# A change to a kernel

A Trainium2 kernel in raw Bass. Each change is traced through the code before it is run; then its result is given, and at the end why.

## The inputs

From the reference program:

~~~python
kernel_name = 'mk_flamingo_gated_d4_seqx_r4_60af94'
~~~

The reference program's inputs, by name, type and shape:

~~~text
x: float32 [8, 256, 256]
ctx_1024: float32 [8, 256, 256]
mask_Bx1xSxS2_bf0: bool [8, 1, 256, 256]
mask_Bx1xS2_ik1: int32 [8, 1, 256]
g_xattn: float32 [4]
g_ffn: float32 [4]
L0_xattn_Wq: float32 [256, 256]
L0_xattn_bq: float32 [256]
L0_xattn_Wk: float32 [256, 256]
L0_xattn_bk: float32 [256]
L0_xattn_Wv: float32 [256, 256]
L0_xattn_bv: float32 [256]
L0_xattn_Wo: float32 [256, 256]
L0_xattn_bo: float32 [256]
L0_ffn_Wg: float32 [256, 8]
L0_ffn_W1: float32 [8, 256, 1024]
L0_ffn_b1: float32 [8, 1024]
L0_ffn_W2: float32 [8, 1024, 256]
L0_ffn_b2: float32 [8, 256]
L0_ffn_Ws1: float32 [256, 1024]
L0_ffn_bs1: float32 [1024]
L0_ffn_Ws2: float32 [1024, 256]
L0_ffn_bs2: float32 [256]
L1_xattn_Wv: float32 [16, 16]
L1_xattn_Wk: float32 [16, 16]
L1_xattn_Wq: float32 [16, 16]
L1_xattn_Wo: float32 [256, 256]
L1_xattn_bo: float32 [256]
L1_ffn_W1: float32 [4, 256, 1024]
L1_ffn_b1: float32 [4, 1024]
L1_ffn_W2: float32 [4, 1024, 256]
L1_ffn_b2: float32 [4, 256]
L1_ffn_Wg: float32 [256, 4]
L1_ffn_bg: float32 [4]
L2_xattn_wq_w: float32 [256, 256]
L2_xattn_wq_b: float32 [256]
L2_xattn_wk_w: float32 [256, 256]
L2_xattn_wk_b: float32 [256]
L2_xattn_wv_w: float32 [256, 256]
L2_xattn_wv_b: float32 [256]
L2_xattn_wo_w: float32 [256, 256]
L2_xattn_wo_b: float32 [256]
L2_xattn_ln_g: float32 [256]
L2_xattn_ln_b: float32 [256]
L2_ffn_q_node_w: float32 [15, 256]
L2_ffn_q_node_b: float32 [15]
L2_ffn_q_w1: float32 [16, 256, 64]
L2_ffn_q_b1: float32 [16, 64]
L2_ffn_q_w2: float32 [16, 64, 256]
L2_ffn_q_b2: float32 [16, 256]
L2_ffn_k_node_w: float32 [15, 256]
L2_ffn_k_node_b: float32 [15]
L2_ffn_k_w1: float32 [16, 256, 64]
L2_ffn_k_b1: float32 [16, 64]
L2_ffn_k_w2: float32 [16, 64, 256]
L2_ffn_k_b2: float32 [16, 256]
L2_ffn_v_node_w: float32 [15, 256]
L2_ffn_v_node_b: float32 [15]
L2_ffn_v_w1: float32 [16, 256, 64]
L2_ffn_v_b1: float32 [16, 64]
L2_ffn_v_w2: float32 [16, 64, 256]
L2_ffn_v_b2: float32 [16, 256]
L3_xattn_Wq: float32 [256, 256]
L3_xattn_bq: float32 [256]
L3_xattn_Wk: float32 [256, 256]
L3_xattn_bk: float32 [256]
L3_xattn_Wv: float32 [256, 256]
L3_xattn_bv: float32 [256]
L3_xattn_Wo: float32 [256, 256]
L3_xattn_bo: float32 [256]
L3_xattn_g0: float32 [256]
L3_xattn_beta0: float32 [256]
L3_ffn_router_w: float32 [8, 256]
L3_ffn_router_b: float32 [8]
L3_ffn_w1: float32 [8, 256, 1024]
L3_ffn_b1: float32 [8, 1024]
L3_ffn_w2: float32 [8, 1024, 256]
L3_ffn_b2: float32 [8, 256]
L3_ffn_gamma: float32 [256]
L3_ffn_beta: float32 [256]
~~~

## The kernel

This version passes the check below. Parts that the changes do not touch are left out, as marked.

~~~python
from contextlib import ExitStack
import concourse.bass as bass
from concourse import mybir
P = 128
NBATCH, SEQ, D = 8, 256, 256
T = NBATCH * SEQ
NT = T // P
BLK = 512
NB = T // BLK
KD = D // P
H, HD = 16, 16
GH = P // HD
F = 1024
NF = F // P
E0, E1 = 9, 4
NLEAF, LEAFW, DEPTH, TREES = 16, 64, 4, 3
# ... lines 17 to 19 left out
BIG = 1.0e30
ALU = mybir.AluOpType
ACT = mybir.ActivationFunctionType
AXX = mybir.AxisListType.X
# ... lines 24 to 28 left out
ds = bass.ds
# ... lines 30 to 34 left out
    ROWS[_name] = (sum(n for _, n in ROWS.values()), _n)
NCOLS = sum(n for _, n in COLS.values())
# ... lines 37 to 52 stand in the diff
T_CHOSEN, T_PLACED, T_STEPS = 12, 35, 38
def wait(eng, sem, value):
    if not isinstance(value, int) or value > 0:
        eng.wait_ge(sem, value)
def decoder_kernel(nc, a, out):
    ctx = ExitStack()
    with ctx:
# ... lines 60 to 68 left out
        def psem(name):
            phase_sems.append(nc.alloc_semaphore(name=name))
            return phase_sems[-1]
# ... lines 72 to 76 left out
        xnT = sb("xnT", [P, KD, T])
        ctxT = sb("ctxT", [P, KD, T])
        wbuf = sb("wbuf", [P, 3, 4096])
        hbuf = sb("hbuf", [P, 4096])
        vbuf = sb("vbuf", [P, 4096])
# ... lines 82 to 90 left out
        xs = sb("xs", [P, 2, D])
        ts = sb("ts", [P, 2, D])
# ... lines 93 to 108 left out
        ident = sb("ident", [P, P])
# ... lines 110 to 114 left out
        rank = sb("rank", [P, E0 - 1])
        logit = sb("logit", [P, NT, E0 - 1])
        rt = sb("rt", [P, 3, NT, E0 - 1])
# ... lines 118 to 120 left out
        step_exp = sb("step_exp", [P, TREES * TSTEPS], I32)
# ... lines 122 to 129 left out
        ps = ctx.enter_context(nc.psum_tensor("ps", [P, 8, 512], F32))
# ... lines 131 to 134 left out
        w1 = [wbuf[:, s, 0:2048].rearrange("p (k f) -> p k f", k=KD) for s in range(3)]
        w2 = [wbuf[:, s, 2048:4096].rearrange("p (f d) -> p f d", f=NF) for s in range(3)]
# ... lines 137 to 170 left out
        class Norm:
            LINKS = 7
            def __init__(self, name, per, w=2):
                self.per, self.w = per, w
                self.link = psem(name + "_link")
                self.rstd = psem(name + "_rstd")
                self.centred = psem(name + "_centred")
# ... lines 178 to 229 left out
        def transpose_pair(pe, bank, src):
            for k in range(KD):
                for t in range(2):
                    ins = pe.transpose(ps[:, bank, k * SEQ + t * P:k * SEQ + (t + 1) * P], src[:, t, k * P:(k + 1) * P], ident[:, :])
            return ins
# ... lines 235 to 237 left out
        def phase_setup():
            cst = psem("cst")
# ... lines 240 to 245 left out
            xs4 = hbuf[:, 3072:4096].rearrange("p (t d) -> p t d", t=4)
            ctx_rows = a["ctx"].rearrange("(t p) d -> p t d", p=P)
            with nc.Block() as block:
# ... lines 249 to 266 left out
                def _(pool):
# ... lines 268 to 279 left out
                    zeros = rt[:, 0, :, :].rearrange("p a b -> p (a b)")
# ... lines 281 to 312 left out
                def _(pe):
                    pe.wait_ge(cst, 4)
                    with pe.Fori(0, NB) as blk:
                        for u in range(2):
                            pe.wait_ge(nrm.link, nrm.done(blk, 0))
                            wait(pe, kept[2 * u], blk)
                            transpose_pair(pe, 2 * u, xs4[:, 2 * u:2 * u + 2, :]).then_inc(turned, 1)
                            pe.wait_ge(ctx_in[u], blk * 16 + 16)
                            wait(pe, kept[2 * u + 1], blk)
                            transpose_pair(pe, 2 * u + 1, prob[:, u].rearrange("p a b s -> p (a b) s")).then_inc(turned, 1)
        def phase_heads(l, sync_tail):
# ... lines 324 to 346 left out
            link = psem(n + "link")
# ... lines 348 to 350 left out
            kmb = [hbuf[:, i * 2048:(i + 1) * 2048].rearrange("p (e g s) -> p e g s", e=2, g=KD) for i in range(2)]
            va = [vbuf[:, i * 1024:(i + 1) * 1024].rearrange("p (t h c) -> p t h c", t=2, h=H) for i in range(2)]
            PT = wbuf[:, 1:3, :].rearrange("p a (b h s) -> p (a b) h s", h=2, s=SEQ)
# ... lines 354 to 361 stand in the diff
                b, rest = divmod(unit - AT[kind], UNITS)
                if rest or not 0 <= b < NBATCH or (kind in ("K0", "K1", "Q0", "Q1") and b % 2):
# ... lines 364 to 398 left out
            with nc.Block() as block:
# ... lines 400 to 403 left out
                def _(pool):
# ... lines 405 to 425 left out
                    def below_diagonal(b, k):
                        g, kt, p = st_tile(k)
# ... lines 428 to 459 left out
                def _(act):
                    def keep_keys(b, m):
# ... lines 462 to 465 left out
                        bias = col("L0_bk", m) if l == 0 else 0.0
                        act.activation(kT[:, m, :], ps[:, a_bank(f"K{m}", b), :], ACT.Identity, bias=bias).then_inc(a_free, 1)
                    def keep_queries(b, m):
                        blk = b // 2
                        act.wait_ge(a_full, a_no[f"Q{m}", b] + 1)
                        bias = col("L0_bq", m) if l == 0 else 0.0
# ... lines 472 to 782 left out
            h_full = psem(n + "h_full")
            h_in = psem(n + "h_in")
# ... lines 785 to 789 left out
            g_full = psem(n + "g_full")
            g_in = psem(n + "g_in")
# ... lines 792 to 799 left out
            link = psem(n + "link")
            tabled = psem(n + "tabled")
            expw = psem(n + "expw")
            cst = psem(n + "cst")
            sent = psem(n + "sent")
# ... lines 805 to 810 left out
            t_full = psem(n + "t_full")
# ... lines 812 to 824 left out
            second = nc.alloc_sbuf_tensor_at(f"{n}second", [P, n_exp, NF * D], F32, offset=places["wbuf"] + 2 * 4 * 4096)
# ... lines 826 to 829 left out
            def hidden(f):
                return ps[:, f % 4, 0:FINE]
# ... lines 832 to 834 left out
            def ring(eng, step):
                for s in range(2 * FIRST):
                    step(s, s % 2, s // 2, False)
                with eng.Fori(FIRST, pairs) as i:
                    for v in range(2):
                        step(i * 2 + v, v, i, False)
                step(steps - 1, 0, pairs, True)
# ... lines 842 to 856 left out
                    def step(ins):
                        count[0] += 1
                        ins.then_inc(link, 1)
                        dve.wait_ge(link, count[0])
# ... lines 861 to 981 left out
                    def ring_step(s, v, k, last):
                        dve.wait_ge(y_full[v], k + 1)
                        dve.wait_ge(y_st[v], k * 16)
                        dve.wait_ge(ld_b[v], k * 32 + 32)
                        dve.tensor_tensor(y_sb[v], ps[:, 4 + v, 0:D], b2_sb[:, v, :], ALU.add).then_inc(y_out[v], 1)
# ... lines 987 to 1117 left out
                    def rows_in(s):
                        act.wait_ge(g_full, s + 1)
                        act.activation(xgT, ps[:, 6, 0:KD * FINE].rearrange("p (k t) -> p k t", k=KD), ACT.Identity).then_inc(g_in, 1)
                    def ring_step(s, v, k, last):
                        act.wait_ge(ld_b[v], k * 32 + 32)
                        for f in range(NF):
                            act.wait_ge(h_full, (s + lead) * NF + (f + 1))
                            act.activation(hs[:, f, :], hidden(f), func, bias=b1_sb[:, v, f:f + 1]).then_inc(h_in, 1)
                        if not last:
                            rows_in(s + 1)
# ... lines 1128 to 1213 left out
                    def rows_T(v, k):
                        pe.wait_ge(ld_g[v], k * 16 + 16)
                        for kk in range(KD):
                            ins = pe.transpose(ps[:, 6, kk * FINE:(kk + 1) * FINE], xg_sb[v][:, kk * P:(kk + 1) * P], ident[:, :])
                        ins.then_inc(g_full, 1)
# ... lines 1219 to 1282 left out
            h_full = psem(n + "h_full")
            h_in = psem(n + "h_in")
# ... lines 1285 to 1287 left out
            g_full = psem(n + "g_full")
            g_in = psem(n + "g_in")
# ... lines 1290 to 1297 left out
            link = psem(n + "link")
            tabled = psem(n + "tabled")
            cst = psem(n + "cst")
            sent = psem(n + "sent")
# ... lines 1302 to 1306 left out
            t_full = psem(n + "t_full")
# ... lines 1308 to 1323 left out
            def hidden(f):
                return ps[:, f % 4, 0:FINE]
# ... lines 1326 to 1328 left out
            def ring(eng, step):
                for s in range(2 * FIRST):
                    step(s, s % 2, s // 2, False)
                with eng.Fori(FIRST, pairs) as i:
                    for v in range(2):
                        step(i * 2 + v, v, i, False)
                step(steps - 1, 0, pairs, True)
# ... lines 1336 to 1350 left out
                    def step(ins):
                        count[0] += 1
                        ins.then_inc(link, 1)
                        dve.wait_ge(link, count[0])
# ... lines 1355 to 1441 left out
                    def ring_step(s, v, k, last):
                        dve.wait_ge(y_full[v], k + 1)
                        dve.wait_ge(y_st[v], k * 16)
                        dve.wait_ge(ld_b[v], k * 32 + 32)
                        dve.tensor_tensor(y_sb[v], ps[:, 4 + v, 0:D], b2_sb[:, v, :], ALU.add).then_inc(y_out[v], 1)
# ... lines 1447 to 1547 left out
                    def rows_in(s):
                        act.wait_ge(g_full, s + 1)
                        act.activation(xgT, ps[:, 6, 0:KD * FINE].rearrange("p (k t) -> p k t", k=KD), ACT.Identity).then_inc(g_in, 1)
                    def ring_step(s, v, k, last):
                        act.wait_ge(ld_b[v], k * 32 + 32)
                        for f in range(NF):
                            act.wait_ge(h_full, s * NF + (f + 1))
                            act.activation(hs[:, f, :], hidden(f), func, bias=b1_sb[:, v, f:f + 1]).then_inc(h_in, 1)
                        if not last:
                            rows_in(s + 1)
# ... lines 1558 to 1618 left out
                    def rows_T(v, k):
                        pe.wait_ge(ld_g[v], k * 16 + 16)
                        for kk in range(KD):
                            ins = pe.transpose(ps[:, 6, kk * FINE:(kk + 1) * FINE], xg_sb[v][:, kk * P:(kk + 1) * P], ident[:, :])
                        ins.then_inc(g_full, 1)
# ... lines 1624 to 1795 left out
        class Single:
            def __init__(self, n):
                self.s_full = psem(n + "s_full")
                self.maxed = psem(n + "maxed")
                self.e_in = psem(n + "e_in")
                self.p_full = psem(n + "p_full")
                self.p_in = psem(n + "p_in")
# ... lines 1803 to 1817 left out
            def exps(self, act, blk, from_psum):
                for u in range(2):
                    for qt in range(2):
# ... lines 1821 to 1823 left out
                        act.activation(dst, src, ACT.Exp, bias=negmax[:, u, qt, 0:1], accum_out=rowsum[:, u, qt, 0:1]).then_inc(self.e_in, 1)
            def turned(self, act, blk):
                for u in range(2):
                    act.wait_ge(self.p_full, blk * 2 + (u + 1))
                    act.activation(probT[:, u].rearrange("p a b -> p (a b)"), ps[:, 6 + u, :], ACT.Identity).then_inc(self.p_in, 1)
# ... lines 1829 to 1836 stand in the diff
            counted = psem(n + "counted")
            cst = psem(n + "cst")
            r_full = psem(n + "r_full")
            r_in = psem(n + "r_in")
            ld_leafm = psem(n + "ld_leafm")
# ... lines 1842 to 1857 stand in the diff
            t_in = psem(n + "t_in")
            o_full = psem(n + "o_full")
            o_in = psem(n + "o_in")
            rg = psem(n + "rg")
# ... lines 1862 to 1868 stand in the diff
                return hbuf[:, o:o + w]
            decs, chA, chB = (hb(i * LT * NLEAF, LT * NLEAF).rearrange("p (t l) -> p t l", l=NLEAF) for i in range(3))
            o = 3 * LT * NLEAF
            chosen, s1, s2, tmp = (hb(o + i * LT * NPAIR, LT * NPAIR) for i in range(4))
            o += 4 * LT * NPAIR
            pq, pn, pa, pb = (hb(o + i * PT, PT) for i in range(4))
            flags = hb(o + 4 * PT, 2 * LT).rearrange("p (t f) -> p t f", f=2)
            upper, ones = oT[:, 0, 0:P], oT[:, 0, P:2 * P]
# ... lines 1877 to 1910 stand in the diff
                    count = [0]
                    def step(ins):
# ... lines 1913 to 1918 stand in the diff
                    nb = small[:, E1:].unsqueeze(1).broadcast_to([P, NT // 2, TREES * NODES])
# ... lines 1920 to 1932 left out
                    first, second = src[:, :, 0::2], src[:, :, 1::2]
                    by_tree = lambda x, e: x.rearrange("p (t e) -> p t e", e=e)
                    step(dve.tensor_tensor(by_tree(chosen, NPAIR), first, second, ALU.add))
                    assert count[0] == T_CHOSEN, count[0]
                    step(dve.tensor_reduce(flags[:, :, 0], first, AXX, ALU.add))
# ... lines 1938 to 1945 stand in the diff
                    step(dve.tensor_copy(s1, total))
                    src, dst, sh = s1, s2, 1
                    while sh < NT:
                        dve.tensor_copy(by_tile(dst)[:, 0:sh, :], by_tile(src)[:, 0:sh, :])
                        step(dve.tensor_tensor(by_tile(dst)[:, sh:, :], by_tile(src)[:, sh:, :], by_tile(src)[:, 0:NT - sh, :], ALU.add))
                        src, dst, sh = dst, src, 2 * sh
# ... lines 1952 to 1960 stand in the diff
                        dve.tensor_copy(by_tree(dst, NPAIR)[:, :, 0:sh], by_tree(src, NPAIR)[:, :, 0:sh])
                        step(dve.tensor_tensor(by_tree(dst, NPAIR)[:, :, sh:], by_tree(src, NPAIR)[:, :, sh:], by_tree(src, NPAIR)[:, :, 0:NPAIR - sh], ALU.add))
# ... lines 1963 to 1965 left out
                    step(dve.tensor_tensor(by_tile(place), by_tile(place), pq.unsqueeze(1).broadcast_to([P, NT, PT]), ALU.add))
                    step(dve.tensor_tensor(tmp, chosen, place, ALU.mult))
# ... lines 1968 to 1996 stand in the diff
                            for qt in range(2):
                                dve.wait_ge(at.s_full, blk * 4 + (2 * u + qt + 1))
                                dve.tensor_reduce(negmax[:, u, qt, 0:1], ps[:, 2 * u + qt, 0:SEQ], AXX, ALU.max, negate=True).then_inc(at.maxed, 1)
# ... lines 2000 to 2014 left out
                        wait(dve, n_full, blk * 2)
# ... lines 2016 to 2071 stand in the diff
                    pool.wait_ge(link, T_PLACED)
                    pool.wait_ge(zeroed, 48)
                    for r in range(TREES):
                        for t in range(NT):
                            pool.indirect_dma_start(a[f"xt{r}"], bass.IndirectOffsetOnAxis(rowt[:, t * TREES + r:t * TREES + r + 1], 0),
                                                    x_row(t), None).then_inc(sent[r], 16)
# ... lines 2078 to 2117 stand in the diff
                                act.wait_ge(t_full, blk * 4 + (2 * i + u + 1))
                                act.activation(dst[:, :, u * SEQ:(u + 1) * SEQ], ps[:, 2 * i + u, :].rearrange("p (k t) -> p k t", k=KD),
                                               ACT.Identity, scale=(1.0 if i else D ** -0.5)).then_inc(t_in, 1)
# ... lines 2121 to 2126 left out
                def _(pe):
# ... lines 2128 to 2134 left out
                    for j in range(NT // 2):
                        wait(pe, r_in, max(0, j - 3))
# ... lines 2137 to 2140 left out
                        ins.then_inc(r_full, 1)
                    pe.wait_ge(link, T_CHOSEN)
# ... lines 2143 to 2187 stand in the diff
                        at.turn(pe, blk)
                        pe.wait_ge(got_v[blk], 64)
                        wait(pe, o_in, blk * 2)
                        for u in range(2):
                            pe.wait_ge(at.p_in, blk * 2 + (u + 1))
# ... lines 2193 to 2199 stand in the diff
                    norm_T(NB - 1)
        def phase_padded(sync_tail):
# ... lines 2202 to 2236 left out
            with nc.Block() as block:
                @block.sync
                def _(sp):
                    sp.dma_start(padi, a["pad"].unsqueeze(0).broadcast_to([P, T])).then_inc(ld_pad, 16)
# ... lines 2241 to 2310 left out
                def _(dve):
# ... lines 2312 to 2319 left out
                    def mask(blk):
                        for u in range(2):
                            sc = prob[:, u, :, 1, :]
                            pm, pa = (x[:, blk * BLK + u * SEQ:blk * BLK + (u + 1) * SEQ].unsqueeze(1).broadcast_to([P, 2, SEQ]) for x in (padm, pada))
                            done = (blk * 2 + u) * 2
# ... lines 2325 to 2330 left out
                    def outputs(blk):
                        for u in range(2):
                            dve.wait_ge(e_in, blk * 2 + (u + 1))
                            dve.reciprocal(rinv[:, u, :, 0], rowsum[:, u, :, 0]).then_inc(inv, 1)
                            dve.wait_ge(inv, blk * 2 + (u + 1))
                            dve.wait_ge(o_full, blk * 2 + (u + 1))
                            for t in range(2):
                                ins = dve.scalar_tensor_tensor(ts4[:, 2 * u + t, :], ps[:, 2 + u, t * D:(t + 1) * D], rinv[:, u, t, 0:1],
                                                               rowsA[:, 1, :], ALU.mult, ALU.add)
                            ins.then_inc(o_in, 1)
                        dve.wait_ge(o_in, blk * 2 + 2)
# ... lines 2342 to 2460 left out
        def phase_last():
# ... lines 2462 to 2470 left out
            h_full, h_in = psem(n + "h_full"), psem(n + "h_in")
            y_full, y_in = psem(n + "y_full"), psem(n + "y_in")
# ... lines 2473 to 2475 left out
            with nc.Block() as block:
# ... lines 2477 to 2548 left out
                def _(pe):
                    with pe.Fori(0, NB) as blk:
# ... lines 2551 to 2560 left out
                        for u in range(2):
# ... lines 2562 to 2569 left out
                            ins.then_inc(y_full, 1)
        LAST_LOAD = (0, 2)
        def during_attn0(sp):
            zero = rt[:, :, :, :].rearrange("p a b c -> p (a b c)")[:, 0:ROW]
            for r in range(TREES):
                sp.dma_start(a[f"xt{r}"].rearrange("(n p) d -> p n d", p=P),
                             zero.unsqueeze(1).broadcast_to([P, TSTEPS * SUB // P, ROW])).then_inc(zeroed, 16)
# ... lines 2577 to 2605 left out
        phase_last()
def tree_records(v):
# ... lines 2608 to 2629 stand in the diff
    from concourse.bass_utils import run_bass_kernel_spmd
    v = {k: np.asarray(x) for k, x in inputs.items()}
    def colsof(x, n):
        return x.reshape(n, P).T
    arrays = {
# ... lines 2635 to 2641 left out
        "rep": np.stack([np.tile(v[f"L1_xattn_{w}"].T, (GH, 1)) for w in ("Wq", "Wk", "Wv")], axis=1),
# ... lines 2643 to 2672 left out
    for r in range(TREES):
        a[f"xt{r}"] = nc.dram_tensor(f"tree{r}_rows", (TSTEPS * SUB, ROW), F32).ap()
        a[f"yt{r}"] = nc.dram_tensor(f"tree{r}_outputs", (TSTEPS * SUB, D), F32).ap()
    a["yg"] = nc.dram_tensor("expert_outputs", (XROWS, D), F32).ap()
# ... lines 2677 to 2679 left out
~~~

## The check

Each version is built for the chip and then run in the instruction-level simulator with its race detector on. The run must end, and the outputs must be finite and agree with the reference within bounds. A version can fail by a data race, a semaphore race, a deadlock, NaN or inf, wrong values, a read of memory that it has not written, or a refusal by the build. The simulator fills memory that was never written with NaN and refuses most reads of bytes that still belong to an earlier tile. The race detector takes semaphore waits and drains, with what follows from them, as order. Queue order serves between TensorE's matmuls and transposes, except in the row-tile case below; on another engine it does not order a compute instruction's write after an earlier compute instruction's read, whatever the distance. It also counts as data races, when nothing orders them, two engines on one PSUM bank and 32-partition quadrant, reads included; two matmuls from different row tiles of one tiling mode into one bank and quadrant; and two Pool instructions in which different Q7 cores both read or both write the same 16 partitions, the cores being counted from each operand's start partition. A wait on an engine's compute instruction covers its earlier compute instructions. Most reads of SBUF or PSUM bytes last written under another tensor's name are refused, padding included.

## Change 1, to the kernel above

~~~diff
--- before.py
+++ after.py
@@ -37,16 +37,17 @@
 NROWS = sum(n for _, n in ROWS.values())
 NSMALL = E1 + TREES * NODES
 NGATEW = (E0 - 1) + E1 + TREES * NODES
-SUB = 256
-STEPS_OF = tuple((n - e) // SUB + e for e, n in ((E0 - 1, 2 * T), (E1, T)))
+SUB = P
 FINE = P
 FINE_OF = tuple((n - e) // FINE + e for e, n in ((E0 - 1, 2 * T), (E1, T)))
 XROWS = 2 * T + max(FINE_OF) * FINE
 NPAIR = NLEAF // 2
 TSTEPS = (T - NPAIR) // SUB + NPAIR
 NFLAG = 2 * TREES
-ROW = D + NFLAG
-REC = 2 * D + 1
+NPART = 3 * NFLAG
+ROW = D + NPART
+ROUND = 6
+REC = 2 * NPAIR * D
 EXP_LINK = 13
 CHOSEN_LINK = (14, 7)
 EXPERT_LINK = (30, 22)
@@ -354,8 +355,8 @@
             avs = [prob[:, i].rearrange("p a b s -> p (a b) s") for i in range(2)]
             ctx_tok = [probT[:, i] for i in range(2)]
             UNITS, LAG = 8, 10
-            AT = {"K0": -6, "K1": -5, "Q0": -4, "Q1": -3, "NMT": 9, "V": 12, "AV0": 16, "AV1": 20,
-                  "TOK0": 22, "TOK1": 23, "BACK": 25, "WO": 27, "LNT": 32}
+            AT = {"K0": -6, "K1": -6, "Q0": -4, "Q1": -4, "NMT": 8, "V": 12, "AV0": 16, "AV1": 20,
+                  "TOK0": 22, "TOK1": 22, "BACK": 24, "WO": 26, "LNT": 32}
             LAST = (NBATCH - 1) * UNITS + AT["LNT"]
             units = range(AT["K0"], LAST + 1)
             def due(kind, unit):
@@ -1829,8 +1830,6 @@
         vtok = rowsF[:, 4:8, :]
         def phase_trees(sync_tail):
             n = "L2f_"
-            SLOTS = 3
-            PER = TSTEPS // SLOTS
             TOTAL = TREES * TSTEPS
             nodes = psem(n + "nodes")
             link = psem(n + "link")
@@ -1842,16 +1841,18 @@
             blank = psem(n + "blank")
             leafm_in = psem(n + "leafm_in")
             sent = [psem(n + f"sent{r}") for r in range(TREES)]
-            ld_g = [psem(n + f"ld_g{v}") for v in range(SLOTS)]
-            ld_r = [psem(n + f"ld_r{v}") for v in range(SLOTS)]
+            ld_w2 = [psem(n + f"ld_tree{r}") for r in range(TREES)]
+            ld_b2, ld_b1 = psem(n + "ld_b2"), psem(n + "ld_b1")
+            part = psem(n + "part")
+            placed = psem(n + "placed")
+            ld_g = [psem(n + f"ld_g{v}") for v in range(ROUND)]
             g_full = psem(n + "g_full")
-            g_in = psem(n + "g_in")
-            f_in = psem(n + "f_in")
+            x_in = psem(n + "x_in")
             h_full = psem(n + "h_full")
             h_in = psem(n + "h_in")
-            y_full = [psem(n + f"y_full{v}") for v in range(SLOTS)]
-            y_out = [psem(n + f"y_out{v}") for v in range(SLOTS)]
-            y_st = [psem(n + f"y_st{v}") for v in range(SLOTS)]
+            y_full = psem(n + "y_full")
+            y_out = psem(n + "y_out")
+            y_st = [psem(n + f"y_st{v}") for v in range(ROUND)]
             got = [psem(n + f"got{r}") for r in range(2)]
             got_v = [psem(n + f"got_v{blk}") for blk in range(NB)]
             t_full = psem(n + "t_full")
@@ -1862,7 +1863,7 @@
             n_full = psem(n + "n_full")
             xT_in = psem(n + "xT_in")
             nrm = Norm(n + "norm", 1, 4)
-            xs4 = hbuf[:, 0:1024].rearrange("p (t d) -> p t d", t=4)
+            xs4 = wbuf[:, 0, 0:1024].rearrange("p (t d) -> p t d", t=4)
             at = Single(n)
             LT, PT = TREES * NT, NPAIR * TREES
             def hb(o, w):
@@ -1877,34 +1878,61 @@
             stepno = dec[:, :, :, :].rearrange("p a b c -> p (a b c)")[:, 0:TSTEPS]
             stage_flat = stage[:, :, :].rearrange("p k t -> p (k t)")
             def x_row(i):
-                return vbuf[:, i * ROW:(i + 1) * ROW] if i < NT - 1 else stage_flat[:, 0:ROW]
-            leafm_room = stage_flat[:, ROW:ROW + TREES * P // 2]
-            leafm = leafm_room.bitcast(BF16).rearrange("p (r c) -> p r c", r=TREES)
-            leafm_ld = rt[0:NFLAG, :, :, :].rearrange("p a b c -> p (a b c)")
+                if i < NT - 2:
+                    return vbuf[:, i * ROW:(i + 1) * ROW]
+                return stage_flat[:, (i - NT + 2) * ROW:(i - NT + 3) * ROW]
+            leafm_room = stage_flat[:, 2 * ROW:2 * ROW + P // 2]
+            leafm = leafm_room.bitcast(BF16)
+            lead = rt[0:NPART, :, :, :].rearrange("p a b c -> p (a b c)")
+            leafm_ld, own = lead[:, 0:P], lead[:, P:P + TREES]
             prob_flat = prob[:, :, :, :, :].rearrange("p a b c s -> p (a b c s)")
             probT_flat = probT[:, :, :, :].rearrange("p a b s -> p (a b s)")
             att_flat = attw[:, 0].rearrange("p w k n -> p (w k n)")
             q_flat, k_flat = (x[:, :, :].rearrange("p k t -> p (k t)") for x in (qT, kT))
-            rows = [prob_flat[:, v * 2 * ROW:(v + 1) * 2 * ROW].rearrange("p (t d) -> p t d", t=2) for v in range(SLOTS)]
-            rec = [att_flat[:, v * REC:(v + 1) * REC] for v in range(SLOTS)]
-            b2r = [q_flat[:, v * D:(v + 1) * D] for v in range(SLOTS)]
-            hid = q_flat[:, SLOTS * D:SLOTS * D + SUB]
-            xT = k_flat[:, 0:KD * SUB].rearrange("p (k t) -> p k t", k=KD)
-            flagTb_room = k_flat[:, KD * SUB:KD * SUB + SLOTS * SUB // 2]
-            flagTb = [flagTb_room[:, v * SUB // 2:(v + 1) * SUB // 2].bitcast(BF16) for v in range(SLOTS)]
-            flagT = [ts[:, 0, :], ts[:, 1, :], xs[:, 0, :]]
-            y_sb = [probT_flat[:, v * 2 * D:(v + 1) * 2 * D].rearrange("p (t d) -> p t d", t=2) for v in range(SLOTS)]
-            outs = [x.rearrange("p (t d) -> p t d", t=NT) for x in (wbuf[:, 1, :], wbuf[:, 2, :], vbuf[:, :])]
-            def ring(eng, step):
+            rows = [prob_flat[:, v * ROW:(v + 1) * ROW] for v in range(ROUND)]
+            y_sb = [probT_flat[:, v * D:(v + 1) * D] for v in range(ROUND)]
+            hid = [q_flat[:, v * SUB:(v + 1) * SUB] for v in range(3)]
+            xT = [k_flat[:, v * D:(v + 1) * D] for v in range(3)]
+            flagT_room = k_flat[:, 3 * D:3 * D + 3 * SUB // 2]
+            flagT = [flagT_room[:, v * SUB // 2:(v + 1) * SUB // 2].bitcast(BF16) for v in range(3)]
+            b2_room = att_flat[:, 0:NPAIR * D // 2]
+            b2T = b2_room.bitcast(BF16)
+            w1s = [att_flat[:, NPAIR * D // 2 + v * D:NPAIR * D // 2 + (v + 1) * D] for v in range(3)]
+            b1c = att_flat[:, NPAIR * D // 2 + 3 * D:NPAIR * D // 2 + 3 * D + TREES * NPAIR].rearrange("p (r e) -> p r e", r=TREES)
+            w1r, w2r = ([wbuf[:, r % 2, i * NPAIR * D:(i + 1) * NPAIR * D].rearrange("p (e c) -> p e c", e=NPAIR) for r in range(TREES)] for i in range(2))
+            b2x = probT_flat[0:NFLAG, 0:NPAIR * D]
+            b2_mid, b2_low = (prob_flat[0:NFLAG, i * NPAIR * D // 2:(i + 1) * NPAIR * D // 2].bitcast(BF16) for i in range(2))
+            def out_tile(r, t):
+                if r == 1:
+                    b, j = t // 4, t % 4
+                    return xnT[:, j // 2, b * BLK + (j % 2) * D:b * BLK + (j % 2 + 1) * D]
+                return (hbuf if r == 0 else vbuf)[:, t * D:(t + 1) * D]
+            def turn_outputs(pe, bank, r, t0):
+                for k in range(KD):
+                    for t in range(2):
+                        ins = pe.transpose(ps[:, bank, k * SEQ + t * P:k * SEQ + (t + 1) * P], out_tile(r, t0 + t)[:, k * P:(k + 1) * P], ident[:, :])
+                return ins
+            class Step:
+                def __init__(self, r, i, j, ahead):
+                    n = r * TSTEPS + j + ahead
+                    self.g = n + i * ROUND
+                    if isinstance(i, int):
+                        r = self.g // TSTEPS
+                    self.r, self.s = r, self.g - r * TSTEPS
+                    self.v3, self.v, self.k = n % 3, n % ROUND, i + n // ROUND
+                def expert(self, eng):
+                    return eng.value_load(step_exp[0:1, ds(self.s + self.r * TSTEPS, 1)], min_val=0, max_val=NPAIR - 1)
+            def ring(eng, step, whole=TSTEPS // ROUND):
                 for r in range(TREES):
-                    whole = PER - (r == TREES - 1)
-                    with eng.Fori(0, whole) as i:
-                        for v in range(SLOTS):
-                            step(r, i * SLOTS + (r * TSTEPS + v), v, i + r * PER, False)
-                for v in range(SLOTS):
-                    step(TREES - 1, TOTAL - SLOTS + v, v, TREES * PER - 1, v == SLOTS - 1)
-            def after(v, k):
-                return (v + 1) % SLOTS, k + (v == SLOTS - 1)
+                    first = int(r == 0)
+                    if first:
+                        for j in range(ROUND):
+                            step(lambda ahead: Step(0, 0, j, ahead))
+                    with eng.Fori(first, whole) as i:
+                        for j in range(ROUND):
+                            step(lambda ahead: Step(r, i, j, ahead))
+                    for s in range(whole * ROUND, TSTEPS):
+                        step(lambda ahead: Step(r, s // ROUND, s % ROUND, ahead))
             with nc.Block() as block:
                 @block.vector
                 def _(dve):
@@ -1913,6 +1941,11 @@
                         count[0] += 1
                         ins.then_inc(link, 1)
                         dve.wait_ge(link, count[0])
+                    dve.wait_ge(ld_b2, 16)
+                    dve.wait_ge(part, 1)
+                    dve.tensor_tensor(b2x, b2x, b2T[0:NFLAG], ALU.subtract).then_inc(part, 1)
+                    dve.wait_ge(part, 3)
+                    dve.tensor_tensor(b2x, b2x, b2_mid, ALU.subtract).then_inc(part, 1)
                     dve.wait_ge(nodes, 1)
                     raw = chB.rearrange("p t l -> p (t l)")[:, 0:LT * NODES]
                     half = NT // 2 * TREES * NODES
@@ -1938,8 +1971,10 @@
                     step(dve.tensor_reduce(flags[:, :, 1], second, AXX, ALU.add))
                     dve.wait_ge(r_in, NT // 2)
                     per_tok = flags.rearrange("p (t r) f -> p t (r f)", t=NT)
-                    step(dve.tensor_copy(vbuf[:, 0:(NT - 1) * ROW].rearrange("p (t d) -> p t d", d=ROW)[:, :, D:ROW], per_tok[:, 0:NT - 1, :]))
-                    step(dve.tensor_copy(x_row(NT - 1)[:, D:ROW], per_tok[:, NT - 1, :]))
+                    for room, first, last in ((vbuf, 0, NT - 2), (stage_flat, NT - 2, NT)):
+                        w = last - first
+                        to = room[:, 0:w * ROW].rearrange("p (t d) -> p t d", d=ROW)[:, :, D:ROW].rearrange("p t (c f) -> p t c f", c=3)
+                        step(dve.tensor_copy(to, per_tok[:, first:last, :].unsqueeze(2).broadcast_to([P, w, 3, NFLAG])))
                     dve.wait_ge(counted, 1)
                     by_tile = lambda x: x.rearrange("p (t e) -> p t e", e=PT)
                     before, total = ps[:, 6, 0:NT * PT], ps[:, 7, 0:NT * PT]
@@ -1952,9 +1987,10 @@
                     step(dve.tensor_tensor(dst, src, total, ALU.subtract))
                     step(dve.tensor_tensor(dst, dst, before, ALU.add))
                     place = dst
-                    step(dve.tensor_scalar(pq, by_tile(src)[:, NT - 1, :], 1.0 / SUB, 1.0, ALU.mult, ALU.add))
-                    below = tmp[:, 0:PT * 8].rearrange("p (e j) -> p e j", j=8)
-                    step(dve.tensor_tensor(below, pq.unsqueeze(2).broadcast_to([P, PT, 8]), rank[:, :].unsqueeze(1).broadcast_to([P, PT, 8]), ALU.is_gt))
+                    step(dve.tensor_scalar(pq, by_tile(src)[:, NT - 1, :], 1.0 / SUB, None, ALU.mult))
+                    dve.wait_ge(cst, 3)
+                    below = tmp[:, 0:PT * NT].rearrange("p (e j) -> p e j", j=NT)
+                    step(dve.tensor_tensor(below, pq.unsqueeze(2).broadcast_to([P, PT, NT]), stepno[:, 0:NT].unsqueeze(1).broadcast_to([P, PT, NT]), ALU.is_gt))
                     step(dve.tensor_reduce(pn, below, AXX, ALU.add))
                     src, dst, other, sh = pn, pa, pb, 1
                     while sh < NPAIR:
@@ -1968,29 +2004,31 @@
                     step(dve.tensor_reduce(flags[:, :, 0], by_tree(tmp, NPAIR), AXX, ALU.add))
                     step(dve.tensor_copy(rowt[:, :], flags[:, :, 0]))
                     assert count[0] == T_PLACED, count[0]
-                    dve.wait_ge(cst, 3)
-                    full = tmp[:, 0:TOTAL * NPAIR].rearrange("p (r s e) -> p r s e", r=TREES, e=NPAIR)
-                    step(dve.tensor_tensor(full, by_tree(src, NPAIR).unsqueeze(2).broadcast_to([P, TREES, TSTEPS, NPAIR]),
+                    wide = hb(0, TOTAL * NPAIR)
+                    step(dve.tensor_tensor(wide.rearrange("p (r s e) -> p r s e", r=TREES, e=NPAIR),
+                                           by_tree(src, NPAIR).unsqueeze(2).broadcast_to([P, TREES, TSTEPS, NPAIR]),
                                            stepno.unsqueeze(1).unsqueeze(3).broadcast_to([P, TREES, TSTEPS, NPAIR]), ALU.is_le))
                     pair_of = s1[:, 0:TOTAL] if place is s2 else s2[:, 0:TOTAL]
-                    step(dve.tensor_reduce(pair_of, tmp[:, 0:TOTAL * NPAIR].rearrange("p (s e) -> p s e", e=NPAIR), AXX, ALU.add))
-                    for r in range(TREES):
-                        e = slice(r * TSTEPS, (r + 1) * TSTEPS)
-                        ins = dve.tensor_scalar(step_exp[:, e], pair_of[:, e], float(NPAIR - 1), float(r * NPAIR), ALU.min, ALU.add)
-                    step(ins)
+                    step(dve.tensor_reduce(pair_of, wide.rearrange("p (s e) -> p s e", e=NPAIR), AXX, ALU.add))
+                    step(dve.tensor_scalar(step_exp[:, :], pair_of, float(NPAIR - 1), None, ALU.min))
                     assert count[0] == T_STEPS, count[0]
                     dve.wait_ge(blank, 1)
-                    def flags_in(g, v):
-                        dve.wait_ge(g_full, g + 1)
-                        dve.tensor_copy(flagT[v][0:NFLAG], ps[0:NFLAG, 7, 0:SUB])
-                        dve.tensor_copy(flagTb[v][0:NFLAG], ps[0:NFLAG, 7, 0:SUB]).then_inc(f_in, 1)
-                    def ring_step(r, g, v, k, last):
-                        if not last:
-                            flags_in(g + 1, after(v, k)[0])
-                        dve.wait_ge(y_full[v], k + 1)
-                        dve.wait_ge(y_st[v], k * 16)
-                        dve.tensor_copy(y_sb[v], ps[:, 3 + v, :].rearrange("p (t d) -> p t d", t=2)).then_inc(y_out[v], 1)
-                    flags_in(0, 0)
+                    dve.wait_ge(ld_leafm, 16)
+                    def rows_in(s):
+                        if not isinstance(s.s, int) or s.s <= 2:
+                            dve.wait_ge(ld_w2[s.r], 16)
+                        e = s.expert(dve)
+                        wait(dve, y_full, s.g - 2)
+                        dve.tensor_copy(w1s[s.v3], w1r[s.r][:, ds(e, 1), :][:, 0, :])
+                        dve.wait_ge(g_full, s.g + 1)
+                        dve.tensor_copy(xT[s.v3], ps[:, s.v3, 0:D])
+                        dve.tensor_scalar(flagT[s.v3][0:NPART], ps[0:NPART, s.v3, D:D + SUB], own[:, s.r:s.r + 1], None, ALU.mult).then_inc(x_in, 1)
+                    def ring_step(at_step):
+                        s = at_step(2)
+                        if s.r < TREES:
+                            rows_in(s)
+                    rows_in(Step(0, 0, 0, 0))
+                    rows_in(Step(0, 0, 1, 0))
                     ring(dve, ring_step)
                     for blk in range(NB):
                         for u in range(2):
@@ -2016,56 +2054,45 @@
                         nrm.result(dve, blk, 0, lambda t: xs4[:, t, :], xp)
                 @block.sync
                 def _(sp):
-                    sp.dma_start(leafm_ld, a["leafm"]).then_inc(ld_leafm, 16)
+                    sp.dma_start(lead[:, 0:P + TREES], a["leafm"]).then_inc(ld_leafm, 16)
+                    sp.dma_start(b2x, a["L2_b2r"]).then_inc(ld_b2, 16)
+                    def load_tree(r):
+                        sp.dma_start(wbuf[:, r % 2, :], a["L2_rec"][r, :, 0:REC]).then_inc(ld_w2[r], 16)
+                    load_tree(0)
+                    load_tree(1)
+                    sp.dma_start(b1c, a["L2_rec"][:, :, REC:REC + NPAIR].rearrange("r p e -> p r e")).then_inc(ld_b1, 16)
                     sync_tail(sp)
-                    def load_weights(r, s, v, k):
-                        e = sp.value_load(step_exp[0:1, ds(s + r * TSTEPS, 1)], min_val=0, max_val=TREES * NPAIR - 1)
-                        wait(sp, y_full[v], k)
-                        sp.dma_start(rec[v], a["L2_rec"][ds(e, 1)].rearrange("e p c -> (e p) c")).then_inc(ld_r[v], 16)
-                        sp.dma_start(b2r[v][0:NFLAG], a["L2_b2r"][ds(e, 1)].rearrange("e p d -> (e p) d")).then_inc(ld_r[v], 16)
-                    def load_rows_of(r, s, v):
-                        wait(sp, g_full, s + (r * TSTEPS - SLOTS + 1))
-                        sp.dma_start(rows[v], a[f"xt{r}"][ds(s * SUB, SUB)].rearrange("(t p) d -> p t d", p=P)).then_inc(ld_g[v], 16)
-                    def store(r, s, v, k):
-                        sp.wait_ge(y_out[v], k + 1)
-                        sp.dma_start(a[f"yt{r}"][ds(s * SUB, SUB)].rearrange("(t p) d -> p t d", p=P), y_sb[v]).then_inc(y_st[v], 16)
-                    def rest(r, s, v, k):
-                        if isinstance(s, int) and s < SLOTS:
-                            store(r - 1, s + TSTEPS - SLOTS, v, k - 1)
-                        else:
-                            store(r, s - SLOTS, v, k - 1)
-                        load_weights(r, s, v, k)
-                        if isinstance(s, int) and s == TSTEPS - 1:
-                            if r < TREES - 1:
-                                sp.wait_ge(sent[r + 1], NT * 16)
-                                load_rows_of(r + 1, 0, 0)
-                        else:
-                            load_rows_of(r, s + 1, (v + 1) % SLOTS)
                     sp.wait_ge(blank, 1)
-                    sp.wait_ge(link, T_STEPS)
-                    for v in range(SLOTS):
-                        load_weights(0, v, v, 0)
+                    sp.wait_ge(part, 5)
+                    for i, src in enumerate((b2_mid, b2_low)):
+                        sp.dma_start(b2T[(i + 1) * NFLAG:(i + 2) * NFLAG], src).then_inc(placed, 16)
+                    sp.wait_ge(placed, 32)
+                    def load_rows_of(s):
+                        wait(sp, g_full, s.g - (ROUND - 1))
+                        sp.dma_start(rows[s.v], a[f"xt{s.r}"][ds(s.s * SUB, SUB)]).then_inc(ld_g[s.v], 16)
+                    def store(s):
+                        sp.wait_ge(y_out, s.g + 1)
+                        sp.dma_start(a[f"yt{s.r}"][ds(s.s * SUB, SUB)], y_sb[s.v]).then_inc(y_st[s.v], 16)
+                    def ring_step(at_step):
+                        done, coming = at_step(0), at_step(8)
+                        store(done)
+                        if isinstance(done.s, int) and done.r == 0 and done.s == TSTEPS - 1:
+                            load_tree(2)
+                        if coming.r < TREES:
+                            if isinstance(coming.s, int) and coming.s == 0:
+                                sp.wait_ge(sent[coming.r], NT * 16)
+                            load_rows_of(coming)
                     sp.wait_ge(sent[0], NT * 16)
-                    for s in range(SLOTS + 1):
-                        load_rows_of(0, s, s % SLOTS)
-                    for r in range(TREES):
-                        if r:
-                            for v in range(SLOTS):
-                                rest(r, v, v, r * PER)
-                        with sp.Fori(1, PER - 1) as i:
-                            for v in range(SLOTS):
-                                rest(r, i * SLOTS + v, v, i + r * PER)
-                        for v in range(SLOTS):
-                            rest(r, TSTEPS - SLOTS + v, v, r * PER + PER - 1)
-                    for v in range(SLOTS):
-                        store(TREES - 1, TSTEPS - SLOTS + v, v, TREES * PER - 1)
+                    for s in range(8):
+                        load_rows_of(Step(0, 0, s, 0))
+                    ring(sp, ring_step, TSTEPS // ROUND - 1)
                 @block.gpsimd
                 def _(pool):
                     pool.memset(ones, 1.0).then_inc(cst, 1)
                     pool.wait_ge(cst, 1)
                     pool.affine_select(out=upper, in_=ones, pattern=[[1, P]], compare_op=ALU.is_gt, fill=0.0,
                                        base=0, channel_multiplier=-1).then_inc(cst, 1)
-                    for room in (q_flat[:, 0:SLOTS * D], flagTb_room, leafm_room, ts[:, :, :], xs[:, 0, :]):
+                    for room in (flagT_room, leafm_room, b2_room):
                         ins = pool.memset(room, 0.0)
                     ins.then_inc(blank, 1)
                     pool.iota(stepno, pattern=[[1, TSTEPS]], base=0, channel_multiplier=0, allow_small_or_imprecise_dtypes=True).then_inc(cst, 1)
@@ -2078,40 +2105,54 @@
                     for r in range(TREES):
                         pool.wait_ge(sent[r], NT * 16)
                     for r in range(TREES):
-                        for v in range(SLOTS):
-                            pool.wait_ge(y_st[v], PER * (r + 1) * 16)
+                        for v in range(ROUND):
+                            pool.wait_ge(y_st[v], len(range(v, TSTEPS * (r + 1), ROUND)) * 16)
                         for t in range(NT):
-                            pool.indirect_dma_start(outs[r][:, t, :], None, a[f"yt{r}"],
+                            pool.indirect_dma_start(out_tile(r, t), None, a[f"yt{r}"],
                                                     bass.IndirectOffsetOnAxis(rowt[:, t * TREES + r:t * TREES + r + 1], 0)).then_inc(got[r] if r < 2 else got_v[t // 4], 16)
                     for blk in range(NB):
                         nrm.power(pool, blk, 0)
                 @block.scalar
                 def _(act):
+                    act.wait_ge(blank, 1)
+                    act.wait_ge(ld_b2, 16)
+                    act.activation(b2T[0:NFLAG], b2x, ACT.Identity).then_inc(part, 1)
+                    act.wait_ge(part, 2)
+                    act.activation(b2_mid, b2x, ACT.Identity).then_inc(part, 1)
+                    act.wait_ge(part, 4)
+                    act.activation(b2_low, b2x, ACT.Identity).then_inc(part, 1)
                     for j in range(NT // 2):
                         act.wait_ge(r_full, j + 1)
                         for t in range(2):
                             ins = act.activation(x_row(2 * j + t)[:, 0:D], ps[:, j % 4, t * D:(t + 1) * D], ACT.Identity)
                         ins.then_inc(r_in, 1)
                     act.wait_ge(ld_leafm, 16)
-                    act.wait_ge(blank, 1)
-                    act.activation(leafm[0:NFLAG].rearrange("p r c -> p (r c)"), leafm_ld, ACT.Identity).then_inc(leafm_in, 1)
-                    def rows_in(g):
-                        act.wait_ge(g_full, g + 1)
-                        act.activation(xT, ps[:, 6, :].rearrange("p (k t) -> p k t", k=KD), ACT.Identity).then_inc(g_in, 1)
-                    def ring_step(r, g, v, k, last):
-                        act.wait_ge(ld_r[v], k * 32 + 32)
-                        act.wait_ge(h_full, g + 1)
-                        act.activation(hid, ps[:, v, 0:SUB], ACT.Relu, bias=rec[v][:, REC - 1:REC]).then_inc(h_in, 1)
-                        if not last:
-                            rows_in(g + 1)
+                    act.activation(leafm[0:NPART], leafm_ld, ACT.Identity).then_inc(leafm_in, 1)
+                    act.wait_ge(ld_b1, 16)
+                    act.wait_ge(link, T_STEPS)
+                    def hidden(s):
+                        e = s.expert(act)
+                        wait(act, y_full, s.g - 2)
+                        act.wait_ge(h_full, s.g + 1)
+                        act.activation(hid[s.v3], ps[:, 3 + s.v3, 0:SUB], ACT.Relu, bias=b1c[:, s.r, ds(e, 1)]).then_inc(h_in, 1)
+                    def outputs(s):
+                        act.wait_ge(y_full, s.g + 1)
+                        if not isinstance(s.k, int) or s.k:
+                            act.wait_ge(y_st[s.v], s.k * 16)
+                        act.activation(y_sb[s.v], ps[:, 3 + s.v3, SUB:SUB + D], ACT.Identity).then_inc(y_out, 1)
+                    def ring_step(at_step):
+                        s = at_step(1)
+                        if s.r < TREES:
+                            hidden(s)
+                        outputs(at_step(0))
                     def norm_T(blk):
                         for u in range(2):
                             act.wait_ge(n_full, blk * 2 + (u + 1))
                             store_T(act, xnT, 6 + u, blk, u).then_inc(xT_in, 1)
-                    rows_in(0)
+                    hidden(Step(0, 0, 0, 0))
                     ring(act, ring_step)
-                    for v in range(SLOTS):
-                        act.wait_ge(y_st[v], TREES * PER * 16)
+                    for v in range(ROUND):
+                        act.wait_ge(y_st[v], len(range(v, TOTAL, ROUND)) * 16)
                     for blk in range(NB):
                         for i, dst in enumerate((qT, kT)):
                             for u in range(2):
@@ -2143,45 +2184,52 @@
                     pe.wait_ge(cst, 2)
                     pe.matmul(ps[:, 6, 0:LT * NPAIR], upper, chosen, start=True, stop=True)
                     pe.matmul(ps[:, 7, 0:LT * NPAIR], ones, chosen, start=True, stop=True).then_inc(counted, 1)
-                    def rows_T(v, k):
-                        pe.wait_ge(ld_g[v], k * 16 + 16)
-                        transpose_pair(pe, 6, rows[v])
-                        for t in range(2):
-                            ins = pe.transpose(ps[0:NFLAG, 7, t * P:(t + 1) * P], rows[v][:, t, D:ROW], ident[:, :])
-                        ins.then_inc(g_full, 1)
-                    def ring_step(r, g, v, k, last):
-                        pe.wait_ge(g_in, g + 1)
-                        pe.wait_ge(f_in, g + 1)
-                        pe.wait_ge(ld_r[v], k * 32 + 32)
-                        w1r, w2r = rec[v][:, 0:D], rec[v][:, D:2 * D]
-                        for kk in range(KD):
-                            pe.matmul(ps[:, v, 0:SUB], w1r[:, kk * P:(kk + 1) * P], xT[:, kk, :], start=(kk == 0), stop=False)
-                        pe.matmul(ps[:, v, 0:SUB], leafm[:, r, :], flagTb[v], start=False, stop=True).then_inc(h_full, 1)
-                        if not last:
-                            rows_T(*after(v, k))
-                        wait(pe, y_out[v], k)
-                        pe.wait_ge(h_in, g + 1)
-                        for t in range(2):
-                            o = ps[:, 3 + v, t * D:(t + 1) * D]
-                            pe.matmul(o, hid[:, t * P:(t + 1) * P], w2r, start=True, stop=False)
-                            ins = pe.matmul(o, flagT[v][:, t * P:(t + 1) * P], b2r[v], start=False, stop=True)
-                        ins.then_inc(y_full[v], 1)
+                    def rows_T(s):
+                        pe.wait_ge(ld_g[s.v], s.k * 16 + 16)
+                        for k in range(KD):
+                            pe.transpose(ps[:, s.v3, k * P:(k + 1) * P], rows[s.v][:, k * P:(k + 1) * P], ident[:, :])
+                        pe.transpose(ps[0:NPART, s.v3, D:D + SUB], rows[s.v][:, D:ROW], ident[:, :]).then_inc(g_full, 1)
+                    def first_product(s):
+                        pe.wait_ge(x_in, s.g + 1)
+                        wait(pe, y_out, s.g - 2)
+                        h = ps[:, 3 + s.v3, 0:SUB]
+                        for k in range(KD):
+                            pe.matmul(h, w1s[s.v3][:, k * P:(k + 1) * P], xT[s.v3][:, k * P:(k + 1) * P], start=(k == 0), stop=False)
+                        pe.matmul(h, leafm, flagT[s.v3], start=False, stop=True).then_inc(h_full, 1)
+                    def second_product(s):
+                        e = s.expert(pe)
+                        pe.wait_ge(h_in, s.g + 1)
+                        y = ps[:, 3 + s.v3, SUB:SUB + D]
+                        pe.matmul(y, hid[s.v3], w2r[s.r][:, ds(e, 1), :][:, 0, :], start=True, stop=False)
+                        pe.matmul(y, flagT[s.v3], b2T.rearrange("p (e d) -> p e d", e=NPAIR)[:, ds(e, 1), :][:, 0, :], start=False, stop=True).then_inc(y_full, 1)
+                    def ring_step(at_step):
+                        coming, near = at_step(2), at_step(1)
+                        if coming.r < TREES:
+                            rows_T(coming)
+                        if near.r < TREES:
+                            first_product(near)
+                        second_product(at_step(0))
                     def norm_T(blk):
                         pe.wait_ge(nrm.link, nrm.done(blk, 0))
                         wait(pe, xT_in, blk * 2)
                         for u in range(2):
                             transpose_pair(pe, 6 + u, xs4[:, 2 * u:2 * u + 2, :]).then_inc(n_full, 1)
                     pe.wait_ge(leafm_in, 1)
-                    rows_T(0, 0)
+                    pe.wait_ge(placed, 32)
+                    for r in range(2):
+                        pe.wait_ge(ld_w2[r], 16)
+                    pe.wait_ge(link, T_STEPS)
+                    rows_T(Step(0, 0, 0, 0))
+                    rows_T(Step(0, 0, 1, 0))
+                    first_product(Step(0, 0, 0, 0))
                     ring(pe, ring_step)
-                    for v in range(SLOTS):
-                        pe.wait_ge(y_out[v], TREES * PER)
+                    pe.wait_ge(y_out, TOTAL)
                     for blk in range(NB):
                         wait(pe, at.e_in, blk * 4)
                         for i in range(2):
                             pe.wait_ge(got[i], NT * 16)
                             for u in range(2):
-                                transpose_pair(pe, 2 * i + u, outs[i][:, blk * 4 + 2 * u:blk * 4 + 2 * u + 2, :]).then_inc(t_full, 1)
+                                turn_outputs(pe, 2 * i + u, i, blk * 4 + 2 * u).then_inc(t_full, 1)
                         pe.wait_ge(t_in, blk * 4 + 4)
                         at.scores(pe, blk)
                         wait(pe, xT_in, max(0, blk - 1) * 2)
@@ -2193,7 +2241,7 @@
                             for t in range(2):
                                 for kt in range(2):
                                     ins = pe.matmul(ps[:, 4 + u, t * D:(t + 1) * D], probT[:, u, kt, t * P:(t + 1) * P],
-                                                    outs[2][:, blk * 4 + 2 * u + kt, :], start=(kt == 0), stop=(kt == 1))
+                                                    out_tile(2, blk * 4 + 2 * u + kt), start=(kt == 0), stop=(kt == 1))
                             ins.then_inc(o_full, 1)
                         if blk:
                             norm_T(blk - 1)
@@ -2608,22 +2656,22 @@
     import numpy as np
     out = []
     for t in "qkv":
-        w1 = v[f"L2_ffn_{t}_w1"].reshape(NPAIR, 2, KD, P, LEAFW).transpose(0, 3, 2, 1, 4).reshape(NPAIR, P, D)
-        out.append(np.concatenate([w1, v[f"L2_ffn_{t}_w2"].reshape(NPAIR, P, D), v[f"L2_ffn_{t}_b1"].reshape(NPAIR, P, 1)], axis=2))
-    return np.concatenate(out)
+        w1 = v[f"L2_ffn_{t}_w1"].reshape(NPAIR, 2, KD, P, LEAFW).transpose(3, 0, 2, 1, 4).reshape(P, NPAIR * D)
+        w2 = v[f"L2_ffn_{t}_w2"].reshape(NPAIR, P, D).transpose(1, 0, 2).reshape(P, NPAIR * D)
+        out.append(np.concatenate([w1, w2, v[f"L2_ffn_{t}_b1"].reshape(NPAIR, P).T], axis=1))
+    return np.stack(out)
 def tree_biases(v):
     import numpy as np
-    out = np.zeros((TREES, NPAIR, NFLAG, D), np.float32)
-    for r, t in enumerate("qkv"):
-        out[r, :, 2 * r:2 * r + 2] = v[f"L2_ffn_{t}_b2"].reshape(NPAIR, 2, D)
-    return out.reshape(TREES * NPAIR, NFLAG, D)
+    return np.concatenate([v[f"L2_ffn_{t}_b2"].reshape(NPAIR, 2, D).transpose(1, 0, 2).reshape(2, NPAIR * D) for t in "qkv"])
 def leaf_masks():
     import numpy as np
-    out = np.zeros((NFLAG, TREES, 2, LEAFW), np.float32)
+    out = np.zeros((NPART, P + TREES), np.float32)
     for r in range(TREES):
         for leaf in range(2):
-            out[2 * r + leaf, r, 1 - leaf] = -BIG
-    return out.reshape(NFLAG, TREES * P)
+            out[2 * r + leaf, (1 - leaf) * LEAFW:(2 - leaf) * LEAFW] = -BIG
+            for part in range(3):
+                out[part * NFLAG + 2 * r + leaf, P + r] = 1.0
+    return out
 def kernel(**inputs):
     import numpy as np
     import concourse.bacc as bacc
~~~

### Trace

1. The hunks, in order.
- Constants: `SUB = P`, so TSTEPS = 2040//128 + 8 = 23 and TOTAL = 69. NPART = 18, ROW = 274, ROUND = 6, REC = 4096. `STEPS_OF` goes.
- `AT` in `phase_heads`: K1, Q1, NMT, TOK1, BACK and WO each come a unit earlier.
- Semaphores of `phase_trees`: six `ld_g` and six `y_st`, single `y_full`, `y_out` and `x_in`, plus `part`, `placed`, `ld_w2`, `ld_b2` and `ld_b1`.
- Views: xs4 moves to wbuf slot 0. New views lie in prob, probT, attw, q, k, wbuf, stage and rt. Gathers go to hbuf, xnT and vbuf. `Step` and `ring` are new.
- DVE: bias split, three flag copies, step table, `rows_in`.
- SP: resident trees, row loads, stores. Pool: memsets and waits. ACT: split, `hidden`, `outputs`. PE: banks 0-2 for transposes, 3-5 for both products.
- Host: layouts of records, biases and masks.

2. Sizes. vbuf holds 14*274 = 3836 of 4096. stage needs 548+64 = 612; its declaration is left out. rt has 3*16*8 = 384 columns and serves 131, and the 274-wide zero source. hbuf scratch ends at 2304+1536+96+96 = 4032. `wide` takes 552 columns of `decs` (768), dead once the leaves are chosen. The k view takes 768+192 = 960 and attw 1024+768+24 = 1816. prob needs 2048, which the [2,2,2,256] uses support. probT also needs 2048, and its declaration is left out. No printed bound is exceeded.

3. Step counts of `link`. The two former flag copies become a loop of two `step` calls. `pq`, `below` and `pn` stay three steps. After T_PLACED come is_le, reduce and min, so 35+3 = 38 = T_STEPS. Does `stepno` exist when `below` reads it? `dve.wait_ge(cst, 3)` now stands before it, and the pool reaches its iota without waiting on DVE. `pq > j` over j = 0..15 gives ceil(count/128), at most 16, so 16 columns suffice; `PT * NT` = 384 fills tmp exactly.

4. Bias split. ACT waits `blank` and `ld_b2` and writes the high part (part = 1). DVE subtracts (2), ACT writes b2_mid (3), DVE subtracts (4), ACT writes b2_low (5). Each increment follows a wait on the previous one, so no value can be met two ways. SP waits 5, copies mid to partitions 6-11 and low to 12-17, then waits 32 before loading rows over prob. Could `y_sb` overwrite `b2x` too early? ACT's first output follows y_full, PE waited `placed`, and SP waited part 5: closed.

5. Values. Scattered rows carry flags three times, at c*6 + 2r + leaf. `own[:, r]` keeps only tree r's rows in all three parts, and b2T has the same row order with columns (e d), matching `tree_biases`. Only part 0 of leafm holds -BIG, at `(1 - leaf) * LEAFW`, so the mask is applied once. Partitions 18-127 of leafm, flagT and b2T are zeroed by the pool before `blank`, which ACT, DVE and SP wait for. PE gets the order through leafm_in, placed and x_in. w1 is transposed to [P, e, k, leaf, w], so `w1s[:, k*P:]` is the right stationary block. w2 and b1 match `w2r` and `b1c`. step_exp loses the r*NPAIR offset, and every reader now indexes within a tree.

6. `Step` arithmetic. At r=1, j=5, ahead=2: n = 30, g = 30+6i, v3 = 0, v = 0, k = i+5, equal to g%3, g%6 and g//6, since 6i vanishes in both moduli. In the symbolic loop i ≤ 2, so s ≤ 17+2 = 19 < 23 and r stays right. SP uses whole = 2: s ≤ 11+8 = 19. Tails use integers and recompute r: SP at g = 15 sees coming g = 23, r = 1, s = 0, and waits `sent[1]`. g = 69 gives r = 3 and is skipped.

7. Deadlock at the start? SP loads 0..7; loads 6 and 7 wait g_full ≥ 1 and 2, given by PE's two leading `rows_T`. DVE does rows_in(0) and (1), then PE first_product(0), ACT hidden(0). In PE step 0, rows_T(2) has its rows, first_product(1) needs x_in 2 and second_product(0) needs h_in 1; both exist. ACT step 0 takes hidden(1) before outputs(0), and PE issues first_product(1) before second_product(0): consistent. Middle g: SP loads g+8 after g_full ≥ g+3, given by rows_T(g+2) in PE step g. DVE rows_in(g+2) needs y_full ≥ g, given by PE step g-1. No cycle.

8. Reuse. flagT of v3 was last read by second_product(g-3), xT and w1s by the earlier first_product(g-3); `wait(dve, y_full, s.g - 2)` covers that. hid has the same wait on ACT. A transpose g into bank g%3 follows first_product(g-2), which waited x_in ≥ g-1, so DVE's read of g-3 is over. For banks 3-5, first_product(g) waits y_out ≥ g-2, meaning y(g-3) is read. PE writes y(g) in that bank only after h_in ≥ g+1. The h group is closed before y's start clears bits. In the ring, no two engines share a bank without waits that order them.

9. DMA reuse. rows[v] is reloaded after g_full ≥ g-5. `y_sb[v]` is written after y_st[v] ≥ 16k, so only one store per semaphore is in flight. Pool thresholds for r=0 are 4 for v=0..4 and 3 for v=5, total 23. The final 69 is 12,12,12,11,11,11. All are full multiples of 16, as the Trainium skill's DMA page requires for landed data.

10. load_tree(2) overwrites wbuf slot 0 after SP's y_out ≥ 23. That implies second_product(22) and its DVE copy are done. Tree 2's rows_in(46) waits ld_w2[2], and PE follows through x_in. xs4 later overwrites columns 0:1024 of that slot, after all DVE copies have reached PE through x_in and the later attention waits.

11. Gathers. hbuf's scratch is read for the last time before T_STEPS. xnT's last early reads are PE's, ordered by the y_st chain. norm_T(blk) stores over tree 1's block only after PE turned it, since n_full comes later in PE order. vbuf rows were scattered, and `sent` waited. Gathered xnT tile t is read back through the same `out_tile`.

12. Legality. Row flags reach PSUM as fp32. DVE reads one PSUM tensor plus a [18,1] SBUF scalar and writes bf16 to SBUF. bf16 operands are paired with bf16. Dynamic bias and weight slices have one element in the dynamic dimension, bounded 0..7. The pool touches no PSUM.

13. Unseen: `a_bank` and the emission order for the moved `AT` units, whether `sync_tail` touches wbuf slot 0, and any leftover use of `STEPS_OF`. The printed lines show no fault there, and the verdict does not rest on them.

14. No fault follows from the printed lines. The riskiest new access is the reload of wbuf slot 0 for tree 2 under PE and DVE reads. `sp.wait_ge(y_out, s.g + 1)` at g = 22 and `dve.wait_ge(ld_w2[s.r], 16)` close it. The forecast is a pass, with residual risk in the unseen `phase_heads` scheduling.

Verdict before the run: it passes the check (chance of passing: 82 in 100).

### Result

The version passed the check.

## Why change 1 passed

A near version failed with a semaphore race:

~~~text
SemaphoreRace: Activation (I-13246) waits for semaphore $128 L2f_ld_b2 >= 16, which can be met by SP (I-12432) (incremented it to 16) and also by SP (I-12435) (incremented it to 32): on hardware the wait may pass after either.
~~~

From that version to this one:

~~~diff
--- before.py
+++ after.py
@@ -1843,5 +1843,5 @@
             sent = [psem(n + f"sent{r}") for r in range(TREES)]
             ld_w2 = [psem(n + f"ld_tree{r}") for r in range(TREES)]
-            ld_b2 = psem(n + "ld_b2")
+            ld_b2, ld_b1 = psem(n + "ld_b2"), psem(n + "ld_b1")
             part = psem(n + "part")
             placed = psem(n + "placed")
@@ -2061,5 +2061,5 @@
                     load_tree(0)
                     load_tree(1)
-                    sp.dma_start(b1c, a["L2_rec"][:, :, REC:REC + NPAIR].rearrange("r p e -> p r e")).then_inc(ld_b2, 16)
+                    sp.dma_start(b1c, a["L2_rec"][:, :, REC:REC + NPAIR].rearrange("r p e -> p r e")).then_inc(ld_b1, 16)
                     sync_tail(sp)
                     sp.wait_ge(blank, 1)
@@ -2129,5 +2129,5 @@
                     act.wait_ge(ld_leafm, 16)
                     act.activation(leafm[0:NPART], leafm_ld, ACT.Identity).then_inc(leafm_in, 1)
-                    act.wait_ge(ld_b2, 32)
+                    act.wait_ge(ld_b1, 16)
                     act.wait_ge(link, T_STEPS)
                     def hidden(s):
~~~

Two waits in the bias set-up are meant for the `b2x` load alone: `dve.wait_ge(ld_b2, 16)` and `act.wait_ge(ld_b2, 16)`. Through the split, everything that waits on `part` depends on them. SP issues `b2x`, `load_tree(0)`, `load_tree(1)` and the `b1c` load with no wait between them. In the passing version only `b2x` increments `ld_b2`, so 16 means that this load has landed; `b1c` increments `ld_b1`, which ACT meets with `act.wait_ge(ld_b1, 16)` before `hidden` reads it as a bias.

In the near version `b1c` also ended in `.then_inc(ld_b2, 16)`. The message names SP I-12432 and I-12435 as two increments that can each meet Activation's wait for `L2f_ld_b2 >= 16`; they are the `b2x` and `b1c` loads, the only two on that semaphore. Issue order on SP does not order their completion. ACT could then convert `b2x` before it had landed. DVE's identical wait had the same weakness, though the message names only Activation. The message states the rule, and the Trainium skill's page "DMA: Bandwidth & Descriptors" gives the hardware reason: DMAs in flight on one semaphore can fill each other's count. Whether a chip would show stale biases was not run.

The trace in hindsight. The forecast was right. Steps 4 to 11 carried it: the split's `part` chain, the step arithmetic, slot reuse and the wbuf reload all recount correctly. There is a gap. Step 1 lists `ld_b2` and `ld_b1`, and step 4 says ACT waits `ld_b2`, but no step counts which DMAs increment it or says that `b1c` needs its own semaphore, the very point where the near version failed. Step 9 applied the full-count rule to `y_st` only. Step 13 and the unprinted stage and probT declarations in step 2 rested on left-out lines; the pass settles, for the build and simulator, that those views fit and that the moved `AT` units raise no fault.

To carry over. When a change adds several DMA loads on one queue, list for every new semaphore each DMA that increments it, and check that a wait for one load's 16 cannot be filled by another load still in flight.
